# A change to a kernel

A Trainium2 kernel in raw Bass. Each change is traced through the code before it is run; then its result is given, and at the end why.

## The inputs

From the reference program:

~~~python
kernel_name = 'mk_conv_attn_hybrid_d2_conv_nhwc128_r4_65f8a1'
~~~

The reference program's inputs, by name, type and shape:

~~~text
x: float32 [8, 16, 16, 32]
L0_conv_w_in: float32 [32, 32]
L0_conv_b_in: float32 [32]
L0_conv_dw_w: float32 [3, 3, 1, 32]
L0_conv_dw_b: float32 [32]
L0_conv_ln_g: float32 [32]
L0_conv_ln_b: float32 [32]
L0_conv_w_off: float32 [32, 144]
L0_conv_b_off: float32 [144]
L0_conv_w_msk: float32 [32, 72]
L0_conv_b_msk: float32 [72]
L0_conv_w_out: float32 [32, 32]
L0_conv_b_out: float32 [32]
L1_ffn_router_w: float32 [32, 8]
L1_ffn_router_b: float32 [8]
L1_ffn_expert_w: float32 [8, 32, 32]
L1_ffn_expert_b: float32 [8, 32]
~~~

## The kernel

This version passes the check below. Parts that the changes do not touch are left out, as marked.

~~~python
from contextlib import ExitStack
import concourse.bass as bass
from concourse import mybir
F32 = mybir.dt.float32
I32 = mybir.dt.int32
ALU = mybir.AluOpType
ACT = mybir.ActivationFunctionType
AX = mybir.AxisListType.X
NI, H, W, C = 8, 16, 16, 32
P = NI * H
G, GC = 8, 4
K = 3
NP = K * K
NOFF, NMSK = 2 * NP * G, NP * G
NPROJ = NOFF + NMSK
PAD = 2 * NI
D = K
TW = 2 * K - 1
NX = 4
CHUNKS = tuple((x0, NX) for x0 in range(0, W, NX))
NCH = len(CHUNKS)
NJ = W * G
SLOTS = 3
PADY = K - 1
HP = H + 2 * PADY
VECTOR_PAIRS = ((0, 0), (1, 0), (0, 1), (0, 2), (1, 1), (1, 2))
POOL_PAIRS = ((2, 0), (2, 1), (2, 2))
PAIRS_OF_ROW = (((0, 0),), ((1, 0), (0, 1)), ((0, 2), (2, 0), (1, 1)), ((2, 1), (1, 2)), ((2, 2),))
PIECES = (((0, 2), (2, 5)), ((0, 5),), ((0, 5),), ((0, 5),), ((0, 2), (2, 4), (4, 5)))
HALVES = 2
GA = 2
GI = NI // GA
GT = GI * HALVES
NT = NI * HALVES
NE = 8
GN_EPS, CONV_EPS, LN_EPS = 1e-5, 1e-6, 1e-5
SCORE_BOUND = float(C)
LOG_EXP = "natural_log_exp_and_others"
OUT_OF_RACE = -1e30
WARM = {"start": 5, "group sums": 5, "squares": 4, "normalised": 1, "hats": 22, "layer norm": 5,
        "projection weights": 1}
def bcast(ap, dim, n):
    shape = list(ap.shape)
    return ap.unsqueeze(dim).to_broadcast(shape[:dim] + [n] + shape[dim:])
def hybrid_block(nc, a, out):
    with ExitStack() as ctx:
        def sb(name, shape, dt=F32):
            return ctx.enter_context(nc.sbuf_tensor(name, shape, dt))
        def sem(name):
            return ctx.enter_context(nc.semaphore(name))
        x_rows = sb("x_rows", [P, W * C])
        x_tok = sb("x_tok", [P, GA, GI, HALVES, C])
# ... lines 53 to 64 left out
        ident = wide_ident[:, PAD:PAD + P]
# ... lines 66 to 85 left out
        w_out_bd = sb("w_out_bd", [P, 4, C])
# ... lines 87 to 119 left out
        sampT = sb("sampT", [P, NI, H, 4])
# ... lines 121 to 129 left out
        row_no = sb("row_no", [P, 1], I32)
        row_f = sb("row_f", [P, 1])
        image_all = sb("image_all", [P, H, W * C])
        image_flat = image_all[:, :, :].rearrange("p y j -> p (y j)")
        taps = image_flat[:, 0:SLOTS * TW * GC * P].rearrange("p (k t c j) -> p k t c j", k=SLOTS, t=TW, c=GC)
        tok = sb("tok", [P, NT, C])
        tok_s = sb("tok_s", [P, NT])
        tok_c = sb("tok_c", [P, NT, C])
        tok_q = sb("tok_q", [P, NT, C])
        tok_v = sb("tok_v", [P, NT])
        tok_d = sb("tok_d", [P, NT])
        tok_r = sb("tok_r", [P, NT])
        lnT = sb("lnT", [P, GA, HALVES, P])
# ... lines 143 to 147 left out
        probs = image_all[:, 0:H // 2, :].rearrange("p y j -> p (y j)").rearrange(
            "p (n h s) -> p n h s", n=NI, h=HALVES)
        att_r = sb("att_r", [P, NT])
        late = prod[:, :, :, :, :].rearrange("p a b k j -> p (a b k j)")
        def late_part(i):
            return late[:, i * NT * C:(i + 1) * NT * C]
        sqT = late_part(1).rearrange("p (a t) -> p a t", a=GA)
        rT = late_part(7).rearrange("p (a t) -> p a t", a=GA)
        tok2 = late_part(0).rearrange("p (t c) -> p t c", c=C)
        attT = late_part(5).rearrange("p (a t) -> p a t", a=GA)
        att = late_part(6).rearrange("p (t c) -> p t c", c=C)
        ln2T = late_part(2).rearrange("p (a h t) -> p a h t", a=GA, h=HALVES)
        logit = sb("logit", [P, NT, NE])
        lsame = sb("lsame", [P, NT, NE])
        first = sb("first", [P, NT, NE])
        second = sb("second", [P, NT, NE])
# ... lines 164 to 172 left out
        ps = ctx.enter_context(nc.psum_tensor("ps", [P, 8, 512], F32))
        image_dram = nc.dram_tensor("image_dram", [P, W * C], F32).ap()
        x_in, vec_in, ln_in, w_in_in, b_in_in, proj_in, tok_in, late_in, img_stored, img_spread, img_in, stored = (
            sem(n) for n in ("x_in", "vec_in", "ln_in", "w_in_in", "b_in_in", "proj_in", "tok_in", "late_in",
                             "img_stored", "img_spread", "img_in", "stored"))
        pool_step, step, act_step = sem("pool_step"), sem("step"), sem("act_step")
        ones_ready, consts, conv_w_ready, w_in_ready, proj_w_ready, x_tok_ready, x_ctok_ready, tok_less_ready, late_ready, my_made, den_ready, pool_lower_ready, pool_weighted, middle_ready, edges_ready, tok2_ready, values_ready, gate_ready, pair_summed = (
            sem(n) for n in ("ones_ready", "consts", "conv_w_ready", "w_in_ready", "proj_w_ready", "x_tok_ready", "x_ctok_ready", "tok_less_ready", "late_ready",
                             "my_made", "den_ready", "pool_lower_ready", "pool_weighted", "middle_ready", "edges_ready", "tok2_ready", "values_ready", "gate_ready", "pair_summed"))
        (xT_done, vec_T, ln_T, x_mean, x_var, conv_done, x_proj_done, conv_T, proj_done, coef_done, image_T, flag_sum,
         taps_used, samp_T, conv_out, tokT_done, varT_done, ln_back, scores_done, pv_done, att_done, ln2T_done, logits_done,
         gateT_done, experts_done, residual_done, bias_done) = (
            sem(n) for n in ("xT_done", "vec_T", "ln_T", "x_mean", "x_var", "conv_done", "x_proj_done", "conv_T",
                             "proj_done", "coef_done", "image_T", "flag_sum", "taps_used", "samp_T", "conv_out",
                             "tokT_done", "varT_done", "ln_back", "scores_done", "pv_done", "att_done", "ln2T_done", "logits_done", "gateT_done",
                             "experts_done", "residual_done", "bias_done"))
        (tap_cols_ready, vec_cols_ready, ln_cols_ready, gn_rstd_ready, conv_squared, conv_rstd_ready, x_proj_ready, lower_ready, gT_ready, probs_ready, abs_ready,
         my_ready, over_ready, sampT_ready, sqT_ready, rT_ready, exp_done, attT_ready, ln2T_ready,
         tok2_squared, tok2_rstd_ready, gap_exp, gateT_ready, act_gated, result_ready) = (
            sem(n) for n in ("tap_cols_ready", "vec_cols_ready", "ln_cols_ready", "gn_rstd_ready", "conv_squared", "conv_rstd_ready", "x_proj_ready", "lower_ready",
                             "gT_ready", "probs_ready", "abs_ready", "my_ready", "over_ready", "sampT_ready",
                             "sqT_ready", "rT_ready", "exp_done", "attT_ready", "ln2T_ready",
                             "tok2_squared", "tok2_rstd_ready", "gap_exp", "gateT_ready", "act_gated", "result_ready"))
        (centring_ready, chan_mean_ready, x_summed, x_segments, x_normed, conv_summed, conv_normed,
         logits_read, upper_ready, last_hats, first_my, rden_ready, vector_weighted, image_ready, flag_ready, taps_ready, far_done, w_out_c_ready, samp_ready, sampT_copied, tok_ready, tok_centred, lnT_ready, first_attT_ready, att_ready,
         tok2_centred, tok2_summed, logits_kept, gap_ready, chosen, rtotal_ready, gate_s_ready, gated_ready, vector_summed, last_result_ready) = (
            sem(n) for n in ("centring_ready", "chan_mean_ready", "x_summed", "x_segments", "x_normed",
                             "conv_summed", "conv_normed", "logits_read", "upper_ready", "last_hats", "first_my", "rden_ready", "vector_weighted", "image_ready",
                             "flag_ready", "taps_ready", "far_done", "w_out_c_ready", "samp_ready", "sampT_copied", "tok_ready", "tok_centred",
                             "lnT_ready", "first_attT_ready", "att_ready", "tok2_centred", "tok2_summed", "logits_kept", "gap_ready",
                             "chosen", "rtotal_ready", "gate_s_ready", "gated_ready", "vector_summed", "last_result_ready"))
        block = ctx.enter_context(nc.Block())
        def pbank(b, n=512, at=0):
            return ps[:, b, at:at + n]
        proj_ps = ps[:, :, :].rearrange("p b (t j) -> p (b t) j", t=2)
        CHUNK_SLOT = (12, 8, 4, 0)
        ACT_LOWER = (2, 3)
        COEF = (0, 2)
        MY = (4, 5)
        SAMPLED, SPARE = 6, 7
        SAMP_T = (7, 1, 2, 3)
        TOK_T, VAR_T = (5, 0), (4, 1)
        CONV_OUT, PV = 2, 6
        SCORE = (4, 5, 6, 7, 0, 1, 2, 3)
        ATT_OUT = (0, 1)
        LN_BACK = (4, 5)
        EXPERT = (5, 3, 4, 1, 0, 3, 4, 2)
        EXPERT_ORDER = (0, 1, 2, 3, 4, 7, 5, 6)
        GATE_T = 5
        ACT_GATED = (3, 7)
        VECTOR_GATED = (0, 1, 2, 4, 5, 6)
        POOL_SUMS = ((0, 0, 2), (1, 0, 2))
        def pixels_of(ty):
            lo, hi = max(0, K - 1 - ty), min(H, H + K - 1 - ty)
            return lo, hi
        def columns_of(ch):
            x0, nx = CHUNKS[ch]
            return slice(x0 * G, (x0 + nx) * G)
        def offsets_of(ch):
            slot = CHUNK_SLOT[ch]
            return proj_ps[:, slot:slot + NX, 0:NOFF].rearrange("p x (s g) -> p x s g", g=G)
        def hats_of(ch, d):
            return hat[:, :, d, columns_of(ch)].rearrange("p s (x g) -> p x s g", g=G)
        def my_bank(i):
            return pbank(MY[i % 2], K * NJ).rearrange("p (k j) -> p k j", k=K)
        def y_weights(engine, ky, dy, dst):
            return engine.tensor_tensor(dst, prob[:, ky:NP:K, :], hat[:, NP + ky:2 * NP:K, dy, :], ALU.mult)
        def x_weights(engine, ky, dy, rows):
            return engine.tensor_tensor(prod[:, ky, dy].rearrange("p (k d) j -> p k d j", d=D), bcast(rows, 2, D),
                                        hat[:, ky:NP:K, :, :], ALU.mult)
        def coef_rows(ty, t0, t1):
            b = COEF[ty % len(COEF)]
            return ps[:, b:b + 2, :].rearrange("p b j -> p (b j)")[:, t0 * P:t1 * P]
        def pieces_ready(ty, piece):
            return sum(len(p) for p in PIECES[:ty]) + piece + 1
        sampled = pbank(SAMPLED, GC * NJ).rearrange("p (c j) -> p j c", c=GC)
        def tokens_of(t, ga, side):
            return t.rearrange("n y (b s h) c -> s (y b) n (h c)", s=2, h=HALVES)[side, :, ga * GI:(ga + 1) * GI, :]
        def on_chip(buf, ga, side):
            return buf[64 * side:64 * side + 64, ga, :, :, :].rearrange("p n h c -> p n (h c)")
        def gated_by_channel(ga, q0, q1):
            return gated[:, ga, q0:q1, :, :, :].rearrange("p q h e c -> p (q h) (e c)").rearrange("p t (c e) -> p t c e", e=NE)
        @block.sync
        def _(sp):
            sp.dma_start(x_rows[:, 0:2 * P], a["x"].rearrange("n y x c -> y n (x c)")[:, :, 0:2 * P]).then_inc(x_in, 16)
            sp.dma_start(vec_rows[0:NP, :, :], bcast(a["dw_w"].rearrange("y x o c -> (y x o) c"), 1, 4)).then_inc(vec_in, 16)
            sp.dma_start(vec_rows[NP:NP + 1, :, :], a["dw_b"].unsqueeze(0).unsqueeze(0).to_broadcast([1, 4, C])).then_inc(vec_in, 16)
            sp.dma_start(w_in4[:, :], a["w_in"].unsqueeze(0).to_broadcast([4, C, C])).then_inc(w_in_in, 16)
            sp.dma_start(proj_raw[0:96, 0:NOFF], a["w_off"].unsqueeze(0).to_broadcast([3, C, NOFF])).then_inc(proj_in, 16)
            sp.dma_start(proj_raw[0:96, NOFF:NPROJ], a["w_msk"].unsqueeze(0).to_broadcast([3, C, NMSK])).then_inc(proj_in, 16)
            sp.dma_start(b_in_cols[:, :], a["b_in"].rearrange("(g c) -> g c", c=GC).unsqueeze(0).to_broadcast([W, G, GC])
                         ).then_inc(b_in_in, 16)
            sp.dma_start(proj_raw[96:97, 0:NOFF], a["b_off"].unsqueeze(0)).then_inc(proj_in, 16)
            sp.dma_start(proj_raw[96:97, NOFF:NPROJ], a["b_msk"].unsqueeze(0)).then_inc(proj_in, 16)
            sp.dma_start(b_out_all[:, :], a["b_out"].unsqueeze(0).to_broadcast([P, C])).then_inc(tok_in, 16)
            for ga in range(GA):
                for side in range(2):
                    sp.dma_start(on_chip(x_tok, ga, side), tokens_of(a["x"], ga, side)).then_inc(tok_in, 16)
            for q in range(4):
                sp.dma_start(expert4[q * C:(q + 1) * C, :, :],
                             a["expert_w"].rearrange("e d c -> d e c")).then_inc(late_in, 16)
            sp.dma_start(expert_b8[:, :], a["expert_b"].unsqueeze(0).to_broadcast([GT, NE, C])).then_inc(late_in, 16)
            sp.dma_start(router4[:, :], a["router_w"].unsqueeze(0).to_broadcast([4, C, NE])).then_inc(late_in, 16)
            sp.dma_start(w_out4[:, :], a["w_out"].unsqueeze(0).to_broadcast([4, C, C])).then_inc(late_in, 16)
            sp.dma_start(router_b_all[:, :], a["router_b"].unsqueeze(0).to_broadcast([P, NE])).then_inc(late_in, 16)
            sp.wait_ge(image_ready, 1)
            for tx in (0, 1, 3, 4):
                lo, hi = max(0, G * (K - 1 - tx)), min(P, P + G * (K - 1 - tx))
                shift = G * (tx - (K - 1))
                sp.dma_start(images[lo:hi, tx, :, :, :], images[lo + shift:hi + shift, K - 1, :, :, :]).then_inc(img_in, 16)
            sp.wait_ge(flag_ready, 1)
            far = sp.value_load(flag[0:1, 0:1], min_val=0, max_val=1)
            with sp.If(far > 0):
                sp.wait_ge(x_proj_ready, 1)
                sp.dma_start(image_dram, x_proj[:, :]).then_inc(img_stored, 16)
                sp.wait_ge(img_stored, 16)
                sp.wait_ge(taps_used, TW)
                for n in range(NI):
                    sp.dma_start(image_all[n:P:NI, :, :],
                                 image_dram[n:P:NI, :].unsqueeze(0).to_broadcast([H, H, W * C])
                                 ).then_inc(img_spread, 16)
            sp.wait_ge(result_ready, 1)
            sp.dma_start(tokens_of(out, 0, 1), on_chip(result, 0, 1)).then_inc(stored, 16)
            sp.wait_ge(last_result_ready, 1)
            sp.dma_start(tokens_of(out, 1, 0), on_chip(result, 1, 0)).then_inc(stored, 16)
            sp.wait_ge(stored, GA * 2 * 16)
        @block.gpsimd
        def _(g):
            count = [0]
            def then(ins):
                count[0] += 1
                ins.then_inc(pool_step, 1)
                g.wait_ge(pool_step, count[0])
            def where(view, pattern, base, mult, op, fill):
                return g.affine_select(out=view, in_=view, compare_op=op, fill=fill, base=base,
                                       pattern=pattern, channel_multiplier=mult)
# ... lines 309 to 378 left out
            for ch in range(NCH - 1):
# ... lines 380 to 382 left out
                if ch not in ACT_LOWER:
                    g.wait_ge(upper_ready, ch + 1)
                    g.tensor_tensor(hat[:, :, 0, j], absoff[:, :, j], hat[:, :, 2, j], ALU.subtract).then_inc(pool_lower_ready, 1)
            g.wait_ge(probs_ready, NCH)
            g.wait_ge(lower_ready, len(ACT_LOWER))
            g.wait_ge(pool_lower_ready, NCH - len(ACT_LOWER))
            g.wait_ge(upper_ready, NCH)
            def rows_for_vector(*numbers):
                for i in numbers:
                    y_weights(g, *VECTOR_PAIRS[i], my[:, VECTOR_PAIRS[i][0], VECTOR_PAIRS[i][1]]).then_inc(my_made, 1)
            def own_pair(i):
                ky, dy = POOL_PAIRS[i]
                then(y_weights(g, ky, dy, my[:, ky, dy]))
                x_weights(g, ky, dy, my[:, ky, dy]).then_inc(pool_weighted, 1)
            g.wait_ge(first_my, 1)
            rows_for_vector(1)
            g.wait_ge(last_hats, 1)
            g.wait_ge(middle_ready, NCH - 1)
            rows_for_vector(2, 3, 4)
# ... lines 402 to 408 left out
            g.tensor_tensor(den[:, :], gen_x[:, 0, :], prob[:, 8, :], ALU.add).then_inc(den_ready, 1)
            g.wait_ge(x_tok_ready, 1)
            then(g.tensor_tensor(tok_q[:, :, 0:C // 2], xt[:, :, 0:C // 2], xt[:, :, C // 2:C], ALU.add))
            for n in (8, 4, 2, 1):
# ... lines 413 to 415 left out
                t = slice(ga * GT, (ga + 1) * GT)
                g.tensor_tensor(x_ctok[:, t, :].rearrange("p (h n) c -> p n h c", h=HALVES), x_tok[:, ga, :, :, :],
                                tok_q[:, t, 0:1].to_broadcast([P, GT, C]).rearrange("p (n h) c -> p n h c", h=HALVES),
                                ALU.subtract).then_inc(x_ctok_ready, 1)
            for ga in range(GA):
                t = slice(ga * GT, (ga + 1) * GT)
                g.wait_ge(tok_centred, ga + 1)
                g.tensor_scalar(tok[:, t, :], tok[:, t, :], -1.0, None, ALU.add).then_inc(tok_less_ready, 1)
            for ga in range(GA):
                t = slice(ga * GT, (ga + 1) * GT)
                g.wait_ge(att_ready, ga + 1)
                g.wait_ge(tok_less_ready, ga + 1)
                g.tensor_tensor(tok2[:, t, :], att[:, t, :], tok[:, t, :], ALU.add).then_inc(tok2_ready, 1)
            g.wait_ge(rtotal_ready, 1)
            g.wait_ge(chosen, 1)
            g.tensor_tensor(gate[:, :, :], second[:, :, :], bcast(top[:, 4, :], 2, NE), ALU.mult).then_inc(gate_ready, 1)
            for ga, q0, q1 in POOL_SUMS:
                g.wait_ge(gated_ready, VECTOR_GATED.index(ga * GI + q1 - 1) + 1)
# ... lines 434 to 439 left out
        def _(pe):
            def keep_warm(bank, n):
                for _ in range(n):
                    pe.matmul(pbank(bank, P), ident, ident, start=True, stop=True)
# ... lines 444 to 450 left out
            pe.transpose(pbank(1, NP + 1), vec_rows[:, :, :].rearrange("r q c -> r (q c)"),
                         ident[0:NP + 1, 0:NP + 1]).then_inc(vec_T, 1)
            keep_warm(7, WARM["group sums"])
            def over_segments(at, even, odd):
                mean = chan_mean[:, :, :].rearrange("p q c -> p (q c)")
                pe.matmul(pbank(0, NI, at), mean, even, start=True, stop=False)
                return pe.matmul(pbank(0, NI, at), mean, odd, start=False, stop=True)
# ... lines 458 to 524 left out
            def add_taps(ty):
                for piece, (t0, t1) in enumerate(PIECES[ty]):
                    pe.wait_ge(taps_ready, pieces_ready(ty, piece))
                    for tx in range(t0, t1):
                        for c in range(GC):
                            last = NI * pixels_of(ty)[1]
                            ins = pe.matmul(ps[0:last, SAMPLED, c * NJ:(c + 1) * NJ], taps[:, ty % SLOTS, tx, c, 0:last], ident,
                                            start=(ty == 0 and tx == 0 and c == 0),
                                            stop=(ty == TW - 1 and tx == TW - 1), is_transpose=True,
                                            skip_group_check=True)
                ins.then_inc(taps_used, 1)
# ... lines 536 to 546 left out
            pe.wait_ge(x_proj_ready, 1)
            pe.matmul(ps[0:1, SPARE, 0:1], over_all[:, :], ones[:, 0:1], start=True, stop=True).then_inc(flag_sum, 1)
            add_taps(1)
            add_weights(3)
# ... lines 551 to 554 left out
            def centred_input(ga):
                for h in range(HALVES):
                    i = ga * GT + h * GI
                    pe.matmul(pbank(TOK_T[ga], P, h * P), x_ctok[:, i:i + GI, :], ident,
                              start=(h == 0), stop=False, skip_group_check=True)
            def tokens_channels_first(ga):
                for h in range(HALVES):
                    for side in range(2):
                        for q in range(GI):
                            ins = pe.matmul(pbank(TOK_T[ga], 64, h * P + side * 64)[q * C:(q + 1) * C, :],
                                            w_out_c[:, 2 * side + h, :], sampT[:, ga * GI + q, :, :], start=False,
                                            stop=(h == HALVES - 1 and side == 1), skip_group_check=True)
                ins.then_inc(tokT_done, 1)
            def variance(ga):
                pe.wait_ge(late_ready, 1)
                pe.wait_ge(sqT_ready, ga + 1)
                pe.matmul(pbank(VAR_T[ga], HALVES * P), same_quad[:, :, :], sqT[:, ga, :], start=True, stop=True).then_inc(varT_done, 1)
            pe.wait_ge(x_proj_ready, 1)
            pe.wait_ge(x_ctok_ready, GA)
            centred_input(0)
            for b in range(4):
                pe.wait_ge(samp_ready, b + 1)
                pe.transpose(pbank(SAMP_T[b], P), samp[:, b * 4 * G:(b + 1) * 4 * G, :].rearrange("p j c -> p (j c)"),
                             ident).then_inc(samp_T, 1)
            centred_input(1)
            pe.wait_ge(w_out_c_ready, 1)
            pe.wait_ge(sampT_ready, 2)
            pe.wait_ge(sampT_copied, 2)
            tokens_channels_first(0)
            tokens_channels_first(1)
            variance(0)
            variance(1)
            def tokens_first(ga):
                for side in range(2):
                    out_ps = ps[64 * side:64 * side + 64, CONV_OUT + ga, 0:GT * C].rearrange("p (h n c) -> p h n c", h=HALVES, n=GI)
                    for n in range(GI):
                        ins = pe.matmul(out_ps[:, :, n, :], sampT[:, ga * GI + n, :, :],
                                        w_out_bd[:, 2 * side:2 * side + 2, :], start=True, stop=True)
                ins.then_inc(conv_out, 1)
            def channels_first(bank, src, ga):
                for h in range(HALVES):
                    i = ga * GT + h * GI
                    t = pe.transpose(pbank(bank, P, h * P), src[:, i:i + GI, :], ident)
                return t
            def scores(ga):
                pe.wait_ge(lnT_ready, ga + 1)
                for q in range(GI):
                    if SCORE[ga * GI + q] >= CONV_OUT and ga == 1:
                        pe.wait_ge(tok_ready, SCORE[ga * GI + q] - CONV_OUT + 1)
                    for h in range(HALVES):
                        ins = pe.matmul(pbank(SCORE[ga * GI + q], 2 * P, h * 2 * P), lnT[q * C:(q + 1) * C, ga, h, :],
                                        lnT[q * C:(q + 1) * C, ga, :, :], start=True, stop=True)
                    if q % 2 == 1:
                        ins.then_inc(scores_done, 1)
            def values_back():
                pe.wait_ge(exp_done, 1)
                for ga in range(GA):
                    for h in range(HALVES):
                        ins = pe.transpose(pbank(LN_BACK[ga], P, h * P), lnT[:, ga, h, :], ident)
                    ins.then_inc(ln_back, 1)
            def weighted(ga):
                pe.wait_ge(exp_done, 2 + ga)
                pe.wait_ge(values_ready, ga + 1)
                for h in range(HALVES):
                    for q in range(GI):
                        ins = pe.matmul(ps[q * C:(q + 1) * C, PV + ga, 0:HALVES * P], tok_q[:, ga * GT + h * GI + q, :],
                                        probs[:, ga * GI + q, h, :], start=(h == 0), stop=(h == HALVES - 1))
                ins.then_inc(pv_done, 1)
            def att_to_tokens(ga):
                pe.wait_ge(first_attT_ready if ga == 0 else attT_ready, 1)
                for h in range(HALVES):
                    ins = pe.matmul(pbank(ATT_OUT[ga], P + GI, h * (P + GI)), attT[:, ga, h * P:(h + 1) * P], ident_sums[:, :],
                                    start=True, stop=True)
                ins.then_inc(att_done, 1)
            def router(ga):
                pe.wait_ge(ln2T_ready, ga + 1)
                for h in range(HALVES):
                    ins = pe.matmul(pbank(PV + ga, GI * NE, h * GI * NE), ln2T[:, ga, h, :], router_bd[:, :, :],
                                    start=True, stop=True)
                ins.then_inc(logits_done, 1)
            def residual(ga):
                pe.wait_ge(tok2_ready, ga + 1)
                pe.wait_ge(logits_kept, ga + 1)
                pe.matmul(pbank(PV + ga, GT * C), ident, tok2[:, ga * GT:(ga + 1) * GT, :], start=True, stop=False,
                          skip_group_check=True)
            def turn_gates():
                pe.wait_ge(gate_ready, 1)
                pe.wait_ge(gated_ready, 1)
                for ga in range(GA):
                    ins = pe.transpose(ps[0:GT * NE, GATE_T, ga * P:(ga + 1) * P], gate[:, ga * GT:(ga + 1) * GT, :], ident)
                ins.then_inc(gateT_done, 1)
            def chosen_bias(ga):
                pe.wait_ge(gateT_ready, 1)
                return pe.matmul(pbank(PV + ga, GT * C), gateT[:, ga, :], expert_b_bd[:, :, :], start=False, stop=(ga == 1),
                                 skip_group_check=True)
            def total(ga, q0, q1):
                return pbank(PV + ga, GT * C).rearrange("p (h q c) -> p h q c", h=HALVES, q=GI)[:, :, q0:q1, :]
            def experts(n):
                ga, q = n // GI, n % GI
                if n in (5, 6):
                    pe.wait_ge(gated_ready, n - 3)
                for h in range(HALVES):
                    ins = pe.matmul(pbank(EXPERT[n], NE * C, h * NE * C), ln2T[q * C:(q + 1) * C, ga, h, :],
                                    expert4[q * C:(q + 1) * C, :, :], start=True, stop=True)
                ins.then_inc(experts_done, 1)
            tokens_first(0)
            scores(0)
            tokens_first(1)
            scores(1)
            values_back()
            weighted(0)
            weighted(1)
            att_to_tokens(0)
            att_to_tokens(1)
            pe.wait_ge(tok2_centred, 1)
            channels_first(2, tok_c, 0).then_inc(ln2T_done, 1)
            pe.wait_ge(late_ready, 5)
            router(0)
            pe.wait_ge(tok2_centred, 2)
            channels_first(2, tok_c, 1).then_inc(ln2T_done, 1)
            router(1)
            for n in EXPERT_ORDER[:6]:
                experts(n)
            residual(0)
            residual(1)
            turn_gates()
            experts(5)
            experts(6)
            chosen_bias(0)
            pe.wait_ge(pair_summed, 1)
            pe.wait_ge(vector_summed, 2)
            pe.matmul(total(0, 0, GI), ident, moe[:, 0].rearrange("p q h c -> p h q c"), start=False, stop=True,
                      skip_group_check=True).then_inc(residual_done, 1)
            chosen_bias(1).then_inc(bias_done, 1)
        @block.scalar
        def _(act):
            count = [0]
            def then(ins):
                count[0] += 1
                ins.then_inc(act_step, 1)
                act.wait_ge(act_step, count[0])
            def inv_sqrt(dst, log, src, epsilon, scale):
                then(act.activation(log, src, ACT.Ln, bias=epsilon, scale=scale))
                return act.activation(dst, log, ACT.Exp, scale=-0.5)
# ... lines 699 to 732 left out
            def exponentials(ch):
                act.wait_ge(logits_read, ch + 1)
                act.activation(prob[:, :, columns_of(ch)], prob[:, :, columns_of(ch)], ACT.Exp).then_inc(probs_ready, 1)
            def magnitudes(ch):
                act.activation(absoff[:, :, columns_of(ch)].rearrange("p s (x g) -> p x s g", g=G), offsets_of(ch),
                               ACT.Abs).then_inc(abs_ready, 1)
            def lower_hats(ch):
                act.activation(hats_of(ch, 0), offsets_of(ch), ACT.Relu, scale=-1.0).then_inc(lower_ready, 1)
# ... lines 741 to 751 left out
            def keep_rows(i):
                ky, dy = VECTOR_PAIRS[i]
                act.wait_ge(my_made, i)
                if i >= 2:
                    act.wait_ge(vector_weighted, i - 1)
                act.activation(my_bank(i), my[:, ky, dy], ACT.Copy).then_inc(my_ready, 1)
# ... lines 758 to 771 left out
            def squares_channels_first(ga):
                act.wait_ge(tokT_done, ga + 1)
                act.activation(sqT[:, ga, :], pbank(TOK_T[ga], HALVES * P), ACT.Square).then_inc(sqT_ready, 1)
            def deviation_channels_first(ga):
                act.wait_ge(varT_done, ga + 1)
                inv_sqrt(rT[:, ga, :], rT[:, ga, :], pbank(VAR_T[ga], HALVES * P), eps[:, 0:1], 1.0 / C).then_inc(rT_ready, 1)
            def squares(ga, centred, squared):
                g = slice(ga * GT, (ga + 1) * GT)
                act.wait_ge(centred, ga + 1)
                act.activation(tok_q[:, g, :], tok_c[:, g, :], ACT.Square).then_inc(squared, 1)
            def deviation(ga, summed, times, ready):
                g = slice(ga * GT, (ga + 1) * GT)
                act.wait_ge(summed, times)
                inv_sqrt(tok_r[:, g], tok_d[:, g], tok_v[:, g], eps[:, 0:1], 1.0 / C).then_inc(ready, 1)
            def exp_scores(n0, n1):
                act.wait_ge(scores_done, n1 // 2)
                b = SCORE[n0]
                act.activation(probs[:, n0:n1, :, :].rearrange("p n h s -> p (n h s)"),
                               ps[:, b:b + n1 - n0, :].rearrange("p b j -> p (b j)"), ACT.Exp, bias=neg_bound[:, :]).then_inc(exp_done, 1)
            def keep_attT():
                act.wait_ge(pv_done, GA)
                act.activation(attT[:, 1, :], pbank(PV + 1, HALVES * P), ACT.Copy).then_inc(attT_ready, 1)
            def keep_ln2T(ga):
                act.wait_ge(ln2T_done, ga + 1)
                act.activation(ln2T[:, ga, :, :].rearrange("p h t -> p (h t)"), pbank(2, 2 * P), ACT.Copy
                               ).then_inc(ln2T_ready, 1)
            def gate_experts(n, h):
                ga, q = n // GI, n % GI
                act.wait_ge(experts_done, EXPERT_ORDER.index(n) + 1)
                for e in range(NE):
                    ins = act.activation(gated_by_channel(ga, q, q + 1)[:, h, :, e], pbank(EXPERT[n], C, (h * NE + e) * C), ACT.Copy,
                                         scale=gate_s[:, ga * GT + h * GI + q, e:e + 1])
                return ins
            def keep_gateT():
                act.wait_ge(gateT_done, 1)
                act.activation(gateT[:, :, :].rearrange("p a j -> p (a j)"), ps[0:GT * NE, GATE_T, 0:GA * P], ACT.Copy
                               ).then_inc(gateT_ready, 1)
# ... lines 809 to 839 left out
        def _(v):
            count = [0]
            def then(ins):
                count[0] += 1
                ins.then_inc(step, 1)
                v.wait_ge(step, count[0])
# ... lines 846 to 879 left out
            def mask_logits(ch):
                slot = CHUNK_SLOT[ch]
                v.wait_ge(proj_done, ch + 1)
                logits = proj_ps[:, slot:slot + NX, NOFF:NPROJ]
                lm = l_max[:, columns_of(ch)].rearrange("p (x g) -> p x g", g=G)
                then(v.tensor_reduce(lm, logits.rearrange("p x (s g) -> p x g s", g=G), AX, ALU.max))
                v.tensor_tensor(prob[:, :, columns_of(ch)].rearrange("p s (x g) -> p x s g", g=G),
                                logits.rearrange("p x (s g) -> p x s g", g=G), bcast(lm, 2, NP),
                                ALU.subtract).then_inc(logits_read, 1)
            def upper_hats(ch):
                v.tensor_scalar(hats_of(ch, 2), offsets_of(ch), 0.0, None, ALU.max).then_inc(upper_ready, 1)
            def products(ty):
                v.wait_ge(coef_done, ty + 1)
                if ty >= SLOTS:
                    v.wait_ge(taps_used, ty - SLOTS + 1)
                y0, y1 = pixels_of(ty)
                for t0, t1 in PIECES[ty]:
                    v.tensor_tensor(taps[:, ty % SLOTS, t0:t1, :, y0 * NI:y1 * NI],
                                    bcast(coef_rows(ty, t0, t1).rearrange("p (t j) -> p t j", j=P)[:, :, y0 * NI:y1 * NI], 2, GC),
                                    images[:, t0:t1, :, ty + y0:ty + y1, :].rearrange("p t c y n -> p t c (y n)"),
                                    ALU.mult).then_inc(taps_ready, 1)
            def weights(i):
                if i > 0:
                    v.wait_ge(my_ready, i)
                x_weights(v, *VECTOR_PAIRS[i], my_bank(i)).then_inc(vector_weighted, 1)
# ... lines 905 to 940 left out
            with v.If(far > 0):
# ... lines 942 to 957 left out
                def nearness(coords, number):
                    v.tensor_scalar(gen_d, coords[:, :, :], number, 1.0, ALU.subtract, ALU.add)
                    v.drain()
                    v.tensor_scalar(gen_q, gen_d, -1.0, 2.0, ALU.mult, ALU.add)
                    v.drain()
                    v.tensor_tensor(gen_d, gen_d, gen_q, ALU.min)
                    v.drain()
# ... lines 965 to 984 left out
                v.drain()
            v.drain().then_inc(far_done, 1)
            v.wait_ge(taps_used, TW)
            v.wait_ge(far_done, 1)
            v.wait_ge(rden_ready, 1)
            for b in range(4):
                j = slice(b * NJ // 4, (b + 1) * NJ // 4)
                v.tensor_tensor(samp[:, j, :], sampled[:, j, :], bcast(rden[:, j], 2, GC), ALU.mult).then_inc(samp_ready, 1)
            for b in (1, 3):
                v.wait_ge(samp_T, b + 1)
                v.tensor_copy(sampT[:, :, :, b].rearrange("p n y -> p y n"),
                              pbank(SAMP_T[b], P).rearrange("p (y n) -> p y n", n=NI)).then_inc(sampT_copied, 1)
            def group(ga):
                return slice(ga * GT, (ga + 1) * GT)
            def centre(ga, src, centred):
                g = group(ga)
                then(v.tensor_reduce(tok_s[:, g], src[:, g, :], AX, ALU.add))
                v.scalar_tensor_tensor(out=tok_c[:, g, :], in0=bcast(tok_s[:, g], 2, C), scalar=-1.0 / C,
                                       in1=src[:, g, :], op0=ALU.mult, op1=ALU.add).then_inc(centred, 1)
            def sum_squares(ga, squared):
                v.wait_ge(squared, ga + 1)
                return v.tensor_reduce(tok_v[:, group(ga)], tok_q[:, group(ga), :], AX, ALU.add)
            def tokens(ga):
                v.wait_ge(conv_out, ga + 1)
                v.tensor_tensor(tok[:, group(ga), :].rearrange("p (h n) c -> p h n c", h=HALVES),
                                     pbank(CONV_OUT + ga, GT * C).rearrange("p (h n c) -> p h n c", h=HALVES, n=GI),
                                x_tok[:, ga, :, :, :].rearrange("p n h c -> p h n c"), ALU.add).then_inc(tok_ready, 1)
            def normalise(ga):
                v.wait_ge(rT_ready, ga + 1)
                v.tensor_tensor(lnT[:, ga, :, :].rearrange("p h t -> p (h t)"), pbank(TOK_T[ga], HALVES * P), rT[:, ga, :],
                                ALU.mult).then_inc(lnT_ready, 1)
            def values(ga):
                v.wait_ge(ln_back, ga + 1)
                v.tensor_scalar(tok_q[:, group(ga), :].rearrange("p t c -> p (t c)"), pbank(LN_BACK[ga], GT * C), 1.0, None,
                                ALU.add).then_inc(values_ready, 1)
            v.wait_ge(x_tok_ready, 1)
            normalise(0)
            tokens(0)
            normalise(1)
            v.wait_ge(tok_ready, 1)
            centre(0, tok, tok_centred)
            tokens(1)
            v.wait_ge(tok_ready, 2)
            centre(1, tok, tok_centred)
            values(0)
            values(1)
            def attended(ga):
                g = group(ga)
                v.wait_ge(att_done, ga + 1)
                o = pbank(ATT_OUT[ga], HALVES * (P + GI)).rearrange("p (h t) -> p h t", h=HALVES)
                inverse = att_r[:, g].rearrange("p (h n) -> p h n", h=HALVES)
                then(v.reciprocal(inverse, o[:, :, P:P + GI]))
                v.scalar_tensor_tensor(out=att[:, g, :].rearrange("p (h n) c -> p h n c", h=HALVES),
                                       in0=o[:, :, 0:P].rearrange("p h (n c) -> p h n c", n=GI), scalar=float(C),
                                       in1=bcast(inverse, 3, C), op0=ALU.mult, op1=ALU.mult).then_inc(att_ready, 1)
                v.wait_ge(att_ready, ga + 1)
                v.scalar_tensor_tensor(out=tok_c[:, g, :], in0=att[:, g, :], scalar=-1.0, in1=tok_c[:, g, :],
                                       op0=ALU.add, op1=ALU.add).then_inc(tok2_centred, 1)
            def logits(ga):
                g = group(ga)
                v.wait_ge(logits_done, ga + 1)
                v.wait_ge(tok2_rstd_ready, ga + 1)
                v.tensor_tensor(logit[:, g, :], pbank(PV + ga, GT * NE).rearrange("p (t e) -> p t e", e=NE),
                                bcast(tok_r[:, g], 2, NE), ALU.mult).then_inc(logits_kept, 1)
                v.wait_ge(logits_kept, ga + 1)
                then(v.tensor_tensor(logit[:, g, :], logit[:, g, :], bcast(router_b_all[:, :], 1, GT), ALU.add))
            def choose():
# ... lines 1052 to 1059 left out
                then(v.scalar_tensor_tensor(out=l_rest[:, :, :], in0=first[:, :, :], scalar=OUT_OF_RACE,
                                            in1=l_rest[:, :, :], op0=ALU.mult, op1=ALU.add))
                v.tensor_reduce(gap, l_rest[:, :, :], AX, ALU.max).then_inc(gap_ready, 1)
                v.wait_ge(gap_ready, 1)
                then(v.tensor_tensor(marks, l_rest[:, :, :], bcast(gap, 2, NE), ALU.is_equal))
# ... lines 1065 to 1077 left out
            def gated_experts(n):
                ga, q = n // GI, n % GI
                by_image = gate_s[:, group(ga), :].rearrange("p (h q) e -> p q h e", h=HALVES)
                v.wait_ge(experts_done, EXPERT_ORDER.index(n) + 1)
                v.tensor_tensor(gated[:, ga, q, :, :, :], pbank(EXPERT[n]).rearrange("p (h e c) -> p h e c", h=HALVES, e=NE),
                                bcast(by_image[:, q, :, :], 3, C), ALU.mult).then_inc(gated_ready, 1)
# ... lines 1084 to 1093 left out
            def sum_experts(n):
                ga, q = n // GI, n % GI
                by_channel = gated[:, ga, q, :, :, :].rearrange("p h e c -> p h c e")
                if n in ACT_GATED:
                    v.wait_ge(act_gated, ACT_GATED.index(n) + 1)
                    by_channel = gated_by_channel(ga, q, q + 1)
                else:
                    v.wait_ge(gated_ready, VECTOR_GATED.index(n) + 1)
                v.tensor_reduce(moe[:, ga, q, :, :], by_channel, AX, ALU.add).then_inc(vector_summed, 1)
# ... lines 1103 to 1118 left out
_ARGS = {"x": "x", "L0_conv_w_in": "w_in", "L0_conv_b_in": "b_in", "L0_conv_dw_w": "dw_w",
# ... lines 1120 to 1123 left out
def kernel(**inputs):
# ... lines 1125 to 1129 left out
    for name, short in _ARGS.items():
        arr = np.ascontiguousarray(inputs[name])
        arrays[f"in_{short}"] = arr
        aps[short] = nc.dram_tensor(f"in_{short}", arr.shape, F32, kind="ExternalInput").ap()
    out = nc.dram_tensor("out_dram", (NI, H, W, C), F32, kind="ExternalOutput").ap()
# ... lines 1135 to 1137 left out
~~~

## The check

Each version is built for the chip and then run in the instruction-level simulator with its race detector on. The run must end, and the outputs must be finite and agree with the reference within bounds. A version can fail by a data race, a semaphore race, a deadlock, NaN or inf, wrong values, a read of memory that it has not written, or a refusal by the build. The simulator fills memory that was never written with NaN and refuses most reads of bytes that still belong to an earlier tile.

## Change 1, to the kernel above

~~~diff
--- before.py
+++ after.py
@@ -38,7 +38,8 @@
 LOG_EXP = "natural_log_exp_and_others"
 OUT_OF_RACE = -1e30
 WARM = {"start": 5, "group sums": 5, "squares": 4, "normalised": 1, "hats": 22, "layer norm": 5,
-        "projection weights": 1}
+        "projection weights": 1,
+        "second token norm": 2}
 def bcast(ap, dim, n):
     shape = list(ap.shape)
     return ap.unsqueeze(dim).to_broadcast(shape[:dim] + [n] + shape[dim:])
@@ -133,7 +134,6 @@
         image_flat = image_all[:, :, :].rearrange("p y j -> p (y j)")
         taps = image_flat[:, 0:SLOTS * TW * GC * P].rearrange("p (k t c j) -> p k t c j", k=SLOTS, t=TW, c=GC)
         tok = sb("tok", [P, NT, C])
-        tok_s = sb("tok_s", [P, NT])
         tok_c = sb("tok_c", [P, NT, C])
         tok_q = sb("tok_q", [P, NT, C])
         tok_v = sb("tok_v", [P, NT])
@@ -151,6 +151,7 @@
         late = prod[:, :, :, :, :].rearrange("p a b k j -> p (a b k j)")
         def late_part(i):
             return late[:, i * NT * C:(i + 1) * NT * C]
+        tok_cT = late_part(8).rearrange("p (a t) -> p a t", a=GA)
         sqT = late_part(1).rearrange("p (a t) -> p a t", a=GA)
         rT = late_part(7).rearrange("p (a t) -> p a t", a=GA)
         tok2 = late_part(0).rearrange("p (t c) -> p t c", c=C)
@@ -180,10 +181,10 @@
             sem(n) for n in ("ones_ready", "consts", "conv_w_ready", "w_in_ready", "proj_w_ready", "x_tok_ready", "x_ctok_ready", "tok_less_ready", "late_ready",
                              "my_made", "den_ready", "pool_lower_ready", "pool_weighted", "middle_ready", "edges_ready", "tok2_ready", "values_ready", "gate_ready", "pair_summed"))
         (xT_done, vec_T, ln_T, x_mean, x_var, conv_done, x_proj_done, conv_T, proj_done, coef_done, image_T, flag_sum,
-         taps_used, samp_T, conv_out, tokT_done, varT_done, ln_back, scores_done, pv_done, att_done, ln2T_done, logits_done,
+         taps_used, samp_T, tok_turned, tokT_done, varT_done, ln_back, scores_done, pv_done, att_done, ln2T_done, logits_done,
          gateT_done, experts_done, residual_done, bias_done) = (
             sem(n) for n in ("xT_done", "vec_T", "ln_T", "x_mean", "x_var", "conv_done", "x_proj_done", "conv_T",
-                             "proj_done", "coef_done", "image_T", "flag_sum", "taps_used", "samp_T", "conv_out",
+                             "proj_done", "coef_done", "image_T", "flag_sum", "taps_used", "samp_T", "tok_turned",
                              "tokT_done", "varT_done", "ln_back", "scores_done", "pv_done", "att_done", "ln2T_done", "logits_done", "gateT_done",
                              "experts_done", "residual_done", "bias_done"))
         (tap_cols_ready, vec_cols_ready, ln_cols_ready, gn_rstd_ready, conv_squared, conv_rstd_ready, x_proj_ready, lower_ready, gT_ready, probs_ready, abs_ready,
@@ -194,11 +195,11 @@
                              "sqT_ready", "rT_ready", "exp_done", "attT_ready", "ln2T_ready",
                              "tok2_squared", "tok2_rstd_ready", "gap_exp", "gateT_ready", "act_gated", "result_ready"))
         (centring_ready, chan_mean_ready, x_summed, x_segments, x_normed, conv_summed, conv_normed,
-         logits_read, upper_ready, last_hats, first_my, rden_ready, vector_weighted, image_ready, flag_ready, taps_ready, far_done, w_out_c_ready, samp_ready, sampT_copied, tok_ready, tok_centred, lnT_ready, first_attT_ready, att_ready,
+         logits_read, upper_ready, last_hats, first_my, rden_ready, vector_weighted, image_ready, flag_ready, taps_ready, far_done, w_out_c_ready, samp_ready, sampT_copied, tokT_kept, tok_centred, lnT_ready, first_attT_ready, att_ready,
          tok2_centred, tok2_summed, logits_kept, gap_ready, chosen, rtotal_ready, gate_s_ready, gated_ready, vector_summed, last_result_ready) = (
             sem(n) for n in ("centring_ready", "chan_mean_ready", "x_summed", "x_segments", "x_normed",
                              "conv_summed", "conv_normed", "logits_read", "upper_ready", "last_hats", "first_my", "rden_ready", "vector_weighted", "image_ready",
-                             "flag_ready", "taps_ready", "far_done", "w_out_c_ready", "samp_ready", "sampT_copied", "tok_ready", "tok_centred",
+                             "flag_ready", "taps_ready", "far_done", "w_out_c_ready", "samp_ready", "sampT_copied", "tokT_kept", "tok_centred",
                              "lnT_ready", "first_attT_ready", "att_ready", "tok2_centred", "tok2_summed", "logits_kept", "gap_ready",
                              "chosen", "rtotal_ready", "gate_s_ready", "gated_ready", "vector_summed", "last_result_ready"))
         block = ctx.enter_context(nc.Block())
@@ -212,9 +213,9 @@
         SAMPLED, SPARE = 6, 7
         SAMP_T = (7, 1, 2, 3)
         TOK_T, VAR_T = (5, 0), (4, 1)
-        CONV_OUT, PV = 2, 6
+        TOK_TURNED, PV = 3, 6
         SCORE = (4, 5, 6, 7, 0, 1, 2, 3)
-        ATT_OUT = (0, 1)
+        ATT_OUT = (5, 1)
         LN_BACK = (4, 5)
         EXPERT = (5, 3, 4, 1, 0, 3, 4, 2)
         EXPERT_ORDER = (0, 1, 2, 3, 4, 7, 5, 6)
@@ -419,8 +420,8 @@
                                 ALU.subtract).then_inc(x_ctok_ready, 1)
             for ga in range(GA):
                 t = slice(ga * GT, (ga + 1) * GT)
-                g.wait_ge(tok_centred, ga + 1)
-                g.tensor_scalar(tok[:, t, :], tok[:, t, :], -1.0, None, ALU.add).then_inc(tok_less_ready, 1)
+                g.tensor_scalar(tok[:, t, :].rearrange("p (h n) c -> p n h c", h=HALVES), x_tok[:, ga, :, :, :], -1.0, None,
+                                ALU.add).then_inc(tok_less_ready, 1)
             for ga in range(GA):
                 t = slice(ga * GT, (ga + 1) * GT)
                 g.wait_ge(att_ready, ga + 1)
@@ -584,13 +585,17 @@
             tokens_channels_first(1)
             variance(0)
             variance(1)
-            def tokens_first(ga):
+            for ga in range(GA):
+                pe.wait_ge(tokT_kept, ga + 1)
+                for h in range(HALVES):
+                    ins = pe.transpose(pbank(TOK_TURNED, P, (ga * HALVES + h) * P), tok_cT[:, ga, h * P:(h + 1) * P], ident)
+            ins.then_inc(tok_turned, 1)
+            def add_conv(ga):
                 for side in range(2):
-                    out_ps = ps[64 * side:64 * side + 64, CONV_OUT + ga, 0:GT * C].rearrange("p (h n c) -> p h n c", h=HALVES, n=GI)
+                    out_ps = ps[64 * side:64 * side + 64, PV + ga, 0:GT * C].rearrange("p (h n c) -> p h n c", h=HALVES, n=GI)
                     for n in range(GI):
-                        ins = pe.matmul(out_ps[:, :, n, :], sampT[:, ga * GI + n, :, :],
-                                        w_out_bd[:, 2 * side:2 * side + 2, :], start=True, stop=True)
-                ins.then_inc(conv_out, 1)
+                        pe.matmul(out_ps[:, :, n, :], sampT[:, ga * GI + n, :, :],
+                                  w_out_bd[:, 2 * side:2 * side + 2, :], start=False, stop=False, skip_group_check=True)
             def channels_first(bank, src, ga):
                 for h in range(HALVES):
                     i = ga * GT + h * GI
@@ -599,8 +604,8 @@
             def scores(ga):
                 pe.wait_ge(lnT_ready, ga + 1)
                 for q in range(GI):
-                    if SCORE[ga * GI + q] >= CONV_OUT and ga == 1:
-                        pe.wait_ge(tok_ready, SCORE[ga * GI + q] - CONV_OUT + 1)
+                    if SCORE[ga * GI + q] == TOK_TURNED:
+                        pe.wait_ge(tok_centred, 1)
                     for h in range(HALVES):
                         ins = pe.matmul(pbank(SCORE[ga * GI + q], 2 * P, h * 2 * P), lnT[q * C:(q + 1) * C, ga, h, :],
                                         lnT[q * C:(q + 1) * C, ga, :, :], start=True, stop=True)
@@ -622,6 +627,7 @@
                 ins.then_inc(pv_done, 1)
             def att_to_tokens(ga):
                 pe.wait_ge(first_attT_ready if ga == 0 else attT_ready, 1)
+                pe.wait_ge(values_ready, GA)
                 for h in range(HALVES):
                     ins = pe.matmul(pbank(ATT_OUT[ga], P + GI, h * (P + GI)), attT[:, ga, h * P:(h + 1) * P], ident_sums[:, :],
                                     start=True, stop=True)
@@ -657,35 +663,40 @@
                     ins = pe.matmul(pbank(EXPERT[n], NE * C, h * NE * C), ln2T[q * C:(q + 1) * C, ga, h, :],
                                     expert4[q * C:(q + 1) * C, :, :], start=True, stop=True)
                 ins.then_inc(experts_done, 1)
-            tokens_first(0)
             scores(0)
-            tokens_first(1)
             scores(1)
             values_back()
             weighted(0)
+            att_to_tokens(0)
             weighted(1)
-            att_to_tokens(0)
-            att_to_tokens(1)
             pe.wait_ge(tok2_centred, 1)
             channels_first(2, tok_c, 0).then_inc(ln2T_done, 1)
+            att_to_tokens(1)
             pe.wait_ge(late_ready, 5)
             router(0)
+            keep_warm(EXPERT[1], WARM["second token norm"])
             pe.wait_ge(tok2_centred, 2)
+            pe.wait_ge(ln2T_ready, 1)
             channels_first(2, tok_c, 1).then_inc(ln2T_done, 1)
+            keep_warm(EXPERT[1], 1)
             router(1)
-            for n in EXPERT_ORDER[:6]:
+            for n in EXPERT_ORDER[:3]:
                 experts(n)
             residual(0)
+            add_conv(0)
+            for n in EXPERT_ORDER[3:6]:
+                experts(n)
             residual(1)
+            add_conv(1)
             turn_gates()
             experts(5)
             experts(6)
             chosen_bias(0)
+            chosen_bias(1).then_inc(bias_done, 1)
             pe.wait_ge(pair_summed, 1)
             pe.wait_ge(vector_summed, 2)
             pe.matmul(total(0, 0, GI), ident, moe[:, 0].rearrange("p q h c -> p h q c"), start=False, stop=True,
                       skip_group_check=True).then_inc(residual_done, 1)
-            chosen_bias(1).then_inc(bias_done, 1)
         @block.scalar
         def _(act):
             count = [0]
@@ -996,19 +1007,12 @@
                               pbank(SAMP_T[b], P).rearrange("p (y n) -> p y n", n=NI)).then_inc(sampT_copied, 1)
             def group(ga):
                 return slice(ga * GT, (ga + 1) * GT)
-            def centre(ga, src, centred):
-                g = group(ga)
-                then(v.tensor_reduce(tok_s[:, g], src[:, g, :], AX, ALU.add))
-                v.scalar_tensor_tensor(out=tok_c[:, g, :], in0=bcast(tok_s[:, g], 2, C), scalar=-1.0 / C,
-                                       in1=src[:, g, :], op0=ALU.mult, op1=ALU.add).then_inc(centred, 1)
             def sum_squares(ga, squared):
                 v.wait_ge(squared, ga + 1)
                 return v.tensor_reduce(tok_v[:, group(ga)], tok_q[:, group(ga), :], AX, ALU.add)
-            def tokens(ga):
-                v.wait_ge(conv_out, ga + 1)
-                v.tensor_tensor(tok[:, group(ga), :].rearrange("p (h n) c -> p h n c", h=HALVES),
-                                     pbank(CONV_OUT + ga, GT * C).rearrange("p (h n c) -> p h n c", h=HALVES, n=GI),
-                                x_tok[:, ga, :, :, :].rearrange("p n h c -> p h n c"), ALU.add).then_inc(tok_ready, 1)
+            def keep_tokT(ga):
+                v.wait_ge(sqT_ready, ga + 1)
+                v.tensor_copy(tok_cT[:, ga, :], pbank(TOK_T[ga], HALVES * P)).then_inc(tokT_kept, 1)
             def normalise(ga):
                 v.wait_ge(rT_ready, ga + 1)
                 v.tensor_tensor(lnT[:, ga, :, :].rearrange("p h t -> p (h t)"), pbank(TOK_T[ga], HALVES * P), rT[:, ga, :],
@@ -1017,15 +1021,12 @@
                 v.wait_ge(ln_back, ga + 1)
                 v.tensor_scalar(tok_q[:, group(ga), :].rearrange("p t c -> p (t c)"), pbank(LN_BACK[ga], GT * C), 1.0, None,
                                 ALU.add).then_inc(values_ready, 1)
-            v.wait_ge(x_tok_ready, 1)
+            keep_tokT(0)
+            keep_tokT(1)
             normalise(0)
-            tokens(0)
+            v.wait_ge(tok_turned, 1)
+            v.tensor_copy(tok_c[:, :, :].rearrange("p t c -> p (t c)"), pbank(TOK_TURNED)).then_inc(tok_centred, 1)
             normalise(1)
-            v.wait_ge(tok_ready, 1)
-            centre(0, tok, tok_centred)
-            tokens(1)
-            v.wait_ge(tok_ready, 2)
-            centre(1, tok, tok_centred)
             values(0)
             values(1)
             def attended(ga):
~~~

### Trace

1. Hunks in order.
- WARM gains "second token norm": 2.
- `tok_s` is dropped. `tok_cT = late_part(8)` is new (floats 4096 to 4607 of `prod`).
- Semaphore `conv_out` becomes `tok_turned`, and `tok_ready` becomes `tokT_kept`.
- CONV_OUT (banks 2, 3) becomes TOK_TURNED = 3. ATT_OUT goes from (0, 1) to (5, 1).
- Pool: `tok` becomes x_tok - 1, with the `tok_centred` wait gone.
- PE: four transposes into bank 3; `tokens_first` becomes `add_conv` into PV + ga; the scores wait changes.
- `att_to_tokens` gains `pe.wait_ge(values_ready, GA)`.
- PE order: att(0) before weighted(1), att(1) after the first turn into bank 2, warm matmuls on bank 3, residuals between experts, `chosen_bias(1)` before the last sum.
- Vector: `centre` and `tokens` go, with the waits on `x_tok_ready`, `conv_out` and `tok_ready`; `keep_tokT` and one copy into `tok_c` arrive.

2. Does `tok_cT` fit and is its space free? `prod[:, ky, dy]` holds 9 x 128 floats and there are nine of them, so 10368 floats; part 8 ends at 4608. Printed late parts are 0, 1, 2, 5, 6 and 7. The bytes lie in the (1, 0) product, read by PE weights. Vector passes `v.wait_ge(taps_used, TW)` first, and by then PE is past its weights, since matmuls complete in program order. A left-out alias such as `gated` would be written only after `experts_done`, which follows the transposes on PE.

3. `keep_tokT(0)` reads bank 5 and `keep_tokT(1)` bank 0. Could ScalarE read the same bank at once? The Trainium skill's PSUM page makes even two reads of one bank and quadrant a collision. `v.wait_ge(sqT_ready, ga + 1)` puts the copy after Square. PE is then on VAR_T banks 4 and 1, so the banks are disjoint.

4. Transposes: after `tokT_kept` 1 and 2, block (ga*2+h)*128 of bank 3 gets [token, (q c)]. `tok_c` flat position is (ga*8+h*4+q)*32+c = ga*256+h*128+q*32+c, the same. The last block ends at 512, one bank. Bank 3's earlier holder is SAMP_T[3], closed by `pe.wait_ge(sampT_copied, 2)`. Each transpose may clear written-bits for the bank, but data stay and nothing accumulates there. TOK_T holds centred input plus convolution through `w_out_c`, which is what `centre` produced.

5. Circular wait? Vector: keep(0), keep(1), normalise(0), wait `tok_turned` 1, copy, normalise(1). PE: variance(0), variance(1), transposes, scores(0) on `lnT_ready` 1. The transposes need only the keeps, which need only the squares. scores(1) needs `lnT_ready` 2, and the bank 3 wait is `tok_centred` 1, raised before normalise(1). No cycle.

6. Score banks. scores(0) takes 4, 5, 6, 7: bank 4 was read before rT(0), and bank 5 by keep(0) and normalise(0), both before `lnT_ready` 1. scores(1) takes 0, 1, 2, 3: banks 0 and 1 close with `lnT_ready` 2, bank 2 with `sampT_ready` 2; SCORE[7] == 3 triggers `pe.wait_ge(tok_centred, 1)`. The count 1 is all the new copy ever raises, and no printed line asks for 2.

7. `tok_c` is written by the vector copy and later read by vector `attended`. Same-engine order alone is not enough by the VectorE page. Is there a semaphore path? Copy, `tok_centred`, PE scores(1), then `att_done`, then `attended`: there is.

8. att_to_tokens(0) now goes to bank 5 before weighted(1). Bank 5 held scores (`exp_done` 1 precedes `values_back`), then LN_BACK[1], read by values(1); `values_ready` 2 closes that. It also needs `first_attT_ready`, whose producer's lines are left out; that copy concerns PV + 0, finished by weighted(0). The printed `keep_attT` waits `pv_done` GA, but raises the other semaphore, `attT_ready`. A first copy waiting for `pv_done` 2 would hang, but no printed line shows that. att_to_tokens(1) writes bank 1 after weighted(1), whose `exp_done` 3 covers the second four scores.

9. Does the earlier attended(0) let anything be overwritten that weighted(1) still reads? weighted(1) reads `tok_q` group 1 and `probs`. squares(0) writes `tok_q` group 0 only; squares(1) waits `tok2_centred` 2, which follows att_done 2 and so weighted(1). No overlap.

10. Bank 2: the first turn follows weighted(1), so scores there are spent. The second turn waits `ln2T_ready` 1, so ScalarE has read the first. Warm matmuls write bank 3 after `exp_done` 3, and experts(1) overwrites them on the same engine. Bank 5 for experts(0) follows `tok2_centred` 2, hence both `attended` reads. experts(3) on bank 1 has the same cover.

11. Pool: `tok` in "p n h c" is [P, 4, 2, 32], like `x_tok[:, ga]`; both are SBUF. `x_tok` was awaited by `g.wait_ge(x_tok_ready, 1)`. Reading `tok` back waits `tok_less_ready`. Dropping `tok_centred` is right because vector no longer touches `tok`. Vector's own `x_tok_ready` wait goes with its only printed read of `x_tok`.

12. Values: old tok2 was att + conv + x - 1; new tok2 is att + x - 1, and `add_conv` supplies conv inside PSUM. Is it accumulated? `residual(ga)` starts the group over all 256 columns and 128 partitions of PV + ga, setting the bits; `add_conv` follows with `start=False`. Its columns (h n c) equal tok2's t = h*4+n order. lhsT is [128, 64], output partitions start at 0 or 64: legal. Each column block gets one addition per side. `sampT` and `w_out_bd` were already needed far earlier, and no printed line rewrites them.

13. PV banks: the residual waits `logits_kept` ga+1, so vector has read the logits. Waiting there after only experts 0, 1, 2 cannot block: logits need `logits_done` and `tok2_rstd_ready`, both ahead of gating. The remaining experts reuse banks 1, 0, 2; bank 2 was released by `ln2T_ready` 2 in router(1). turn_gates reuses bank 5 after `gated_ready` 1; experts 5 and 6 wait 2 and 3.

14. `chosen_bias(1)` closes bank 7 earlier, with residual, convolution and bias all in. `bias_done` no longer implies `residual_done`. The consumers are left out; bank 6's completion has its own `residual_done`, so a reader of either bank has a signal of its own.

15. Weighing: no printed line gives a fault. The riskiest new access is att_to_tokens(0) into bank 5 ahead of weighted(1); `pe.wait_ge(values_ready, GA)` closes its memory side, and the unseen wait behind `first_attT_ready` is the remaining exposure to a hang. The accumulation in `add_conv` is closed by the residual's `start=True`. The forecast is a pass.

Verdict before the run: it passes the check (chance of passing: 83 in 100).

### Result

The version passed the check. It also gave the right result on a Trainium2 chip.

## Why change 1 passed

A near version failed with a data race:

~~~text
PsumBankConflict: PSUM bank conflict (core 0): Activation READ(ps) and the earlier PE WRITE(ps) both use PSUM bank 2, partitions 0-31, and nothing orders them: the earlier instruction is PE instruction #385 and engine Activation is only synchronized with PE instructions through #384.
Prior Instruction I-718 :  PE Matmult out=[dt.float32@ps_set+1024:[[4096, 128], [1, 128]]] in=[dt.float32@wide_ident_set+16:[[160, 128], [1, 128]], dt.float32@wide_ident_set+16:[[160, 128], [1, 128]]] start_tensor_calc=True stop_tensor_calc=True tile_size=(128, 128) tile_position=(0, 0) 
[cut]
~~~

From that version to this one:

~~~diff
--- before.py
+++ after.py
@@ -675,9 +675,9 @@
             pe.wait_ge(late_ready, 5)
             router(0)
-            keep_warm(EXPERT[7], WARM["second token norm"])
+            keep_warm(EXPERT[1], WARM["second token norm"])
             pe.wait_ge(tok2_centred, 2)
             pe.wait_ge(ln2T_ready, 1)
             channels_first(2, tok_c, 1).then_inc(ln2T_done, 1)
-            keep_warm(EXPERT[7], 1)
+            keep_warm(EXPERT[1], 1)
             router(1)
             for n in EXPERT_ORDER[:3]:
~~~

The easiest place to break is bank 2 around the two turns of `tok_c`. `channels_first(2, tok_c, ga).then_inc(ln2T_done, 1)` hands bank 2 to ScalarE, whose `keep_ln2T` waits `ln2T_done` and reads `pbank(2, 2 * P)`. PE's next write there therefore needs its own wait on that read. For the second turn `pe.wait_ge(ln2T_ready, 1)` gives it. The first warm matmuls follow `router(0)`, which has itself waited `ln2T_ready` 1. For the single warm matmul after the second turn only the choice of bank does.

`keep_warm(EXPERT[1], ...)` targets bank 3. Its scores were consumed before `weighted(1)` passed `exp_done` 3 (the `exp_scores` calls are left out), and `experts(1)` next overwrites it on PE.

In the near version `EXPERT[7]` is 2. The message shows an ident-by-ident write at `ps_set+1024`, bank 2, as PE #385, while Activation is synchronized only through #384. This is the single warm matmul directly after the second turn against `keep_ln2T(1)`, since those two PE instructions are adjacent. The first call is not exposed: `router(0)` waits `ln2T_ready` 1 before it, and `keep_ln2T(1)` waits for the second turn, which PE issues after it. The single matmul could also overwrite turned data before the copy.

The deciding rule, from the PSUM page and the message: accesses by two engines to one bank and quadrant must be ordered. The chip run confirms this version; no chip run of the near version is shown.

The trace in hindsight. The forecast was right. Step 10 decided it: "Warm matmuls write bank 3 after `exp_done` 3", though it did not say that bank 2 would race with `keep_ln2T`. Step 3 has false words: "PE is then on VAR_T banks 4 and 1". When `keep_tokT(0)` passes on `sqT_ready` 1, only `tokT_done` 1 is implied, so PE may still be writing bank 0 in `tokens_channels_first(1)`; bank 5 remains disjoint. Step 8's open doubt, a first copy waiting for `pv_done` 2, is settled, as the run ended. Steps 8 and 14 rested partly on left-out lines, and `exp_done` 3 covering the second four scores rested on unseen calls.

To carry over. When filler matmuls are added between PSUM turns, check that their bank is not one that another engine was just signalled to read; either that reader's completion must be awaited or the bank must already be free.
